# A change to a kernel

A Trainium2 kernel in raw Bass. Each change is traced through the code before it is run; then its result is given, and at the end why.

## The inputs

From the reference program:

~~~python
kernel_name = 'mk_vit_tower_d2_tok_img768_r4_2d0731'
~~~

The reference program's inputs, by name, type and shape:

~~~text
x: float32 [64, 3, 112, 112]
L0_tok_ln1_g: float32 [768]
L0_tok_ln1_b: float32 [768]
L0_tok_W: float32 [768, 192]
L0_tok_b: float32 [192]
L0_tok_ln2_g: float32 [192]
L0_tok_ln2_b: float32 [192]
L0_attn_W_qkv: float32 [192, 576]
L0_attn_b_qkv: float32 [576]
L0_attn_W_proj: float32 [192, 192]
L0_attn_b_proj: float32 [192]
L0_attn_W_gp: float32 [192, 49]
L0_attn_alpha: float32 [1]
L0_ffn_f_know: float32 [128, 192, 128]
L0_ffn_r_know: float32 [128, 128, 192]
L0_ffn_W_fk: float32 [192, 64]
L0_ffn_b_fk: float32 [64]
L0_ffn_W_rk: float32 [192, 64]
L0_ffn_b_rk: float32 [64]
L0_ffn_emb_fk: float32 [128, 64]
L0_ffn_emb_rk: float32 [128, 64]
L1_attn_qkv_w: float32 [576, 192]
L1_attn_qkv_b: float32 [576]
L1_attn_proj_w: float32 [192, 192]
L1_attn_proj_b: float32 [192]
L1_attn_temperature: float32 [1]
L1_ffn_switch_w: float32 [192, 8]
L1_ffn_switch_b: float32 [8]
L1_ffn_w1: float32 [8, 192, 768]
L1_ffn_b1: float32 [8, 768]
L1_ffn_w2: float32 [8, 768, 192]
L1_ffn_b2: float32 [8, 192]
~~~

## The kernel

This version passes the check below. Parts that the changes do not touch are left out, as marked.

~~~python
import itertools
import math
from contextlib import ExitStack
import concourse.bass as bass
from concourse import mybir
ALU = mybir.AluOpType
ACT = mybir.ActivationFunctionType
AX = mybir.AxisListType
F32 = mybir.dt.float32
I32 = mybir.dt.int32
U32 = mybir.dt.uint32
BF16 = mybir.dt.bfloat16
P = 128
# ... lines 14 to 16 left out
TILES = -(-TOKENS // P)
# ... lines 18 to 30 left out
EXPERTS = 8
HIDDEN = 768
CAPACITY = int(1.25 * TOKENS / EXPERTS)
EXPERT_SLOTS = -(-CAPACITY // P) * P
MOE_SLOTS = EXPERTS * EXPERT_SLOTS
# ... lines 36 to 53 left out
class Program:
# ... lines 55 to 66 left out
    def sem(self, name):
        self.of_stage.append(self.nc.alloc_semaphore(name))
        return self.of_stage[-1]
    def stage(self, build, *args):
        self.of_stage = []
        build(self.nc, self, *args)
        for sem in self.cleared:
            self.nc.release_semaphore(sem)
        nums = sorted(sem.num for sem in self.of_stage)
# ... lines 76 to 105 left out
def set_constants(pool, m):
# ... lines 107 to 113 left out
    pool.affine_select(out=m.ident[:, :], in_=m.ident[:, :], compare_op=ALU.not_equal, fill=1.0,
                       base=0, pattern=[[-1, P]], channel_multiplier=1).then_inc(s["c_ident"], 1)
def load_later(sp, m, a):
# ... lines 117 to 134 left out
    for dst, src in ((m.w_switch[:, :, :], a["L1_ffn_switch_w"].rearrange("(h q) n -> q h n", h=2)),
                     (m.r_switch[:, :], row_to_all(a["L1_ffn_switch_b"], EXPERTS)),
# ... lines 137 to 156 left out
def rstd_of_variance(pool, m, mv, rstd, now, n, sem, before):
    pool.tensor_scalar(rstd[:, now], mv[:, now, 1], EPS, None, ALU.add).then_inc(sem, 1)
    pool.wait_ge(sem, before + 1)
    pool.tensor_tensor(rstd[:, now], rstd[:, now], m.minus_half[:, 0:n], ALU.pow).then_inc(sem, 1)
    pool.wait_ge(sem, before + 2)
# ... lines 162 to 174 left out
class Embeddings:
    def __init__(self, p, m, bank):
        self.m, self.bank = m, bank
        self.step, self.pstep, self.turned, self.taken = [p.sem("emb_" + n) for n in ("step", "pstep", "turned", "taken")]
# ... lines 179 to 195 left out
    def take(self, dve):
        dve.wait_ge(self.turned, 1)
        dve.tensor_copy(self.m.emb_t[:, :], self.bank[:, 0:P]).then_inc(self.taken, 1)
# ... lines 199 to 207 left out
def front(nc, p, m, a):
    s = m.sems
    for n in ("c_tok", "c_rows", "c_emb", "c_ident"):
        s[n] = p.sem(n)
    s["c_x"] = [p.sem(f"c_x{g}") for g in range(TURNS)]
    (folded, means_ready, bias_ready, centre_ready, x_part, x_stats, x_step, turned, xt_ready, y_ready, y_scaled, y_part, y_stats, y_step, centred,
     shifted, part, stats, passed, spread) = [p.sem("tok_" + n) for n in (
# ... lines 215 to 231 left out
    qk = GroupProjection(p, m, ln.lifted, [n % 4 if late[n] else 7 for n in range(len(late))])
    with nc.Block() as block:
# ... lines 234 to 239 left out
        def _(dve):
# ... lines 241 to 299 left out
            emb.take(dve)
# ... lines 301 to 347 left out
        def _(act):
            def lift(t):
# ... lines 350 to 352 left out
                act.activation(m.xt_patches[t % 2][:, 0:4 * P], xt_ps[t % 2][0][:, :], ACT.Copy)
                act.activation(m.xt_patches[t % 2][:, 4 * P:6 * P], xt_ps[t % 2][1][:, 0:2 * P], ACT.Copy).then_inc(xt_ready, 1)
            load_token_rows(act, m, a)
            lift(0)
            for slot in range(TILES + LN_LAG + 1):
# ... lines 358 to 361 left out
                for c, o in pieces[slot]:
                    qk.take(act, c, o)
# ... lines 364 to 405 left out
class LayerNorm:
    def __init__(self, p, m, name, stats, banks=(5, 6, 7)):
        self.m, self.stats = m, stats
        self.banks = list(itertools.islice(itertools.cycle(banks), TILES))
        self.rstd_step, self.xn_ready, self.turned, self.lifted = [p.sem(f"{name}_{n}") for n in (
            "rstd_step", "xn_ready", "turned", "lifted")]
# ... lines 412 to 425 left out
    def turn_tile(self, pe, t):
        m, taken = self.m, self.banks[0:t]
        pe.wait_ge(self.xn_ready, t + 1)
        if self.banks[t] in taken:
            pe.wait_ge(self.lifted, t - taken[::-1].index(self.banks[t]))
# ... lines 431 to 437 left out
    def lift_tile(self, act, t):
        m = self.m
        act.wait_ge(self.turned, t + 1)
        act.activation(m.xt[:, :, t * P:(t + 1) * P],
                       m.bank[self.banks[t]][0:DH, 0:2 * P].rearrange("q (c n) -> q c n", c=2),
                       ACT.Copy).then_inc(self.lifted, 1)
# ... lines 444 to 449 left out
class Projection:
# ... lines 451 to 453 left out
    def __init__(self, p, m, name, w, bias, loaded):
        self.m, self.w, self.bias, self.loaded = m, w, bias, loaded
        self.ready, self.out = [p.sem(f"{name}_{n}") for n in ("ready", "out")]
# ... lines 457 to 468 left out
    def take(self, act, c, n, bank):
        m, o = self.m, self.HALVES[n]
        at = QSTRIDE - SEQ + c * self.PER * QSTRIDE
        act.wait_ge(self.ready, 4 * c + n + 1)
        if o < 2:
            out = m.q1[:, o, at:at + self.PER * QSTRIDE].rearrange("q (i k) -> q i k", k=QSTRIDE)[:, :, 0:SEQ]
            got = bank[0:DH, 0:self.N].rearrange("q (i k) -> q i k", k=SEQ)
        else:
            out, got = m.k1[:, o - 2, c * self.N:(c + 1) * self.N], bank[0:DH, 0:self.N]
        act.activation(out, got, ACT.Identity, bias=self.bias[:, o:o + 1]).then_inc(self.out, 1)
class GroupProjection:
    PER = 8
    N = PER * SEQ
    def __init__(self, p, m, lifted, banks):
        self.m, self.lifted, self.banks = m, lifted, banks
        self.ready, self.out, self.scaled = [p.sem("qk0_" + n) for n in ("ready", "out", "scaled")]
# ... lines 485 to 493 left out
    def spread(self, act, c):
        m = self.m
        for h in range(2):
            act.activation(m.kg[:, c, h, :, SEQ:2 * SEQ], m.w_gp[:, h, :].unsqueeze(1).broadcast_to([DH, self.PER, SEQ]), ACT.Copy)
    def product(self, pe, c, o):
# ... lines 499 to 501 left out
        pe.wait_ge(self.lifted, self.tiles_of(c))
# ... lines 503 to 509 left out
    def take(self, act, c, o):
        m = self.m
        if c == 0 and o == 0:
            act.wait_ge(self.scaled, 1)
            act.wait_ge(m.sems["c_attn0"], m.n_attn0)
        act.wait_ge(self.ready, 4 * c + o + 1)
        got = self.bank(c, o)
        if o < 2:
            act.activation(m.qd[:, c, o, :], got, ACT.Identity, bias=m.b_qk0[:, o:o + 1]).then_inc(self.out, 1)
        else:
            act.activation(m.kg[:, c, o - 2, :, 0:SEQ], got.rearrange("q (i k) -> q i k", k=SEQ),
                           ACT.Identity, bias=m.b_qk0[:, o:o + 1], scale=SCALE).then_inc(self.out, 1)
def group_attention(nc, p, m):
    s = m.sems
    (scores_ready, peaks, lowered, exp_ready, sums, inverses, probs_ready, v_ready, v_out, groups_turned, groups_out,
     group_ready, mixed, weights_ready, weights_turned, weights_out, heads_ready, heads_out, gate, cleared) = [
        p.sem("a0_" + n) for n in (
# ... lines 527 to 531 left out
    with ExitStack() as mem:
# ... lines 533 to 555 left out
        with nc.Block() as block:
# ... lines 557 to 703 left out
            def _(act):
                act.wait_ge(s["c_attn0"], m.n_attn0)
                act.activation(a_col[:, 0:1], m.alpha[:, :], ACT.Exp, scale=-1.0).then_inc(gate, 1)
                def lift_weights(g):
# ... lines 708 to 710 left out
                    act.activation(weights_t[:, :], T[:, 2 * P:4 * P], ACT.Copy).then_inc(weights_out, 1)
# ... lines 712 to 716 left out
                def lift_groups(g):
# ... lines 718 to 720 left out
                    act.activation(groups_t[:, :], T[:, 0:2 * P], ACT.Copy).then_inc(groups_out, 1)
                def lift_heads(g):
                    act.wait_ge(heads_ready, g + 1)
                    images = m.at[:, :, 8 * g * SEQ:8 * (g + 1) * SEQ].rearrange("q c (k h b) -> q c k h b", k=2, h=2)
                    for half in range(2):
                        for c in range(2):
                            ins = act.activation(
                                images[:, c, :, half, :],
                                O[half][0:DH, c * 4 * SEQ:(c + 1) * 4 * SEQ].rearrange("q (k b) -> q k b", k=2), ACT.Copy)
# ... lines 730 to 739 left out
def output_projection(nc, p, m, name, heads, w, r_bias):
    ready, with_bias, added, part, aggregated, stats, passed = [p.sem(f"{name}_{n}") for n in (
# ... lines 742 to 787 left out
def route(nc, p, m):
    (z_ready, z_out, logits_ready, top, index, shifted, exp_done, mark, four_set, hot, hot_turned, hot_out, less, e4, dsum,
     denom, inverse, passed) = [p.sem("route_" + n) for n in (
# ... lines 791 to 793 left out
    stored = p.sem("route_stored")
    with ExitStack() as mem:
# ... lines 796 to 806 left out
        with nc.Block() as block:
# ... lines 808 to 839 left out
            def _(act):
# ... lines 841 to 845 left out
                def tile(g, b):
# ... lines 847 to 853 left out
                    for r in range(2):
                        act.wait_ge(hot_turned, 2 * t + r + 1)
                        act.activation(m.chosen[r][:, bass.ds(t * P, P)], m.bank[4 + 2 * r + b][:, 0:P],
                                       ACT.Copy).then_inc(hot_out, 1)
# ... lines 858 to 901 left out
class ProjectionBias:
    def __init__(self, p, m):
        self.m = m
        self.ready, self.scaled = [p.sem("pb_" + n) for n in ("ready", "scaled")]
# ... lines 906 to 922 left out
class SlotOrder:
    GROUPS = TILES // GROUP
    BANKS = (2, 3, 4, 5, 6)
    def __init__(self, p, m, r, area, sb):
        self.m, self.r = m, r
        (self.cleared, self.counted, self.step, self.incl_ready, self.masked, self.turned, self.zmax, self.split,
         self.hot, self.placed, self.table_read, self.begun_ready, self.steps_ready, self.stepped, self.listed, self.spread, self.before_ready,
         self.found) = [
            p.sem(f"order{r}_" + n) for n in (
# ... lines 932 to 939 left out
        self.before = area(2 * P).rearrange("q (a n) -> q a n", a=2)
# ... lines 941 to 1062 left out
class Windows:
    LAG = 3
    def __init__(self, nc, p, m, r, name, rows, weights, parts, kh, kp, oh, op, slots, product, stepped, first=None):
# ... lines 1066 to 1068 left out
        self.w_ready = first.w_ready if first else [p.sem(f"{name}_w_ready{i}") for i in range(W_RING)]
        used = lambda n, ring: [len(range(i, n, ring)) if first else 0 for i in range(ring)]
        self.w_used, self.x_used, self.o_used = used(STEPS, W_RING), used(SLOT_TILES, X_RING), used(SLOT_TILES, O_RING)
        self.turned, self.xt_out, self.padded, self.o_ready, self.o_out, self.back, self.rows_out = [
            p.sem(f"{name}_" + n) for n in ("turned", "xt_out", "padded", "o_ready", "o_out", "back", "rows_out")]
# ... lines 1074 to 1121 left out
    def lift(self, act, t):
        m = self.m
        act.wait_ge(self.turned, t + 1)
        act.activation(self.slots[:, :, t * P:(t + 1) * P],
                       m.bank[t % 2][0:self.kp, 0:self.kh * P].rearrange("q (h n) -> q h n", h=self.kh), ACT.Copy)\
# ... lines 1127 to 1173 left out
    def lift_back(self, act, t):
# ... lines 1175 to 1178 left out
        act.activation(self.o[:, t % O_RING, :], m.bank[6 + t % 2][:, 0:self.n], ACT.Copy).then_inc(self.rows_out, 1)
def neuron_layers(nc, p, m, a):
# ... lines 1181 to 1187 left out
    cleared, reordered = p.sem("feat_cleared"), p.sem("feat_reordered")
# ... lines 1189 to 1283 left out
class FeatureSums:
    def __init__(self, p, m, sent):
        self.m, self.sent = m, sent
        self.loaded = [p.sem(f"sums_loaded{g}") for g in range(TURNS)]
        self.weighted, self.halved, self.summed, self.stored = [p.sem("sums_" + n) for n in (
# ... lines 1289 to 1320 left out
class SparseAttention:
# ... lines 1322 to 1325 left out
    def __init__(self, p, m, area, after_xn):
        self.m = m
        names = ("k_blocks", "scores_ready", "scores_out", "top1", "rest1", "top2", "rest2", "top3", "lowered", "exp_ready",
                 "masked", "kept_ready", "summed", "inverse", "scaled", "cleared", "v_ready", "v_cleared", "v_blocks",
                 "probs_turned", "probs_out", "heads_ready", "heads_out", "passed")
        (self.k_blocks, self.scores_ready, self.scores_out, self.top1, self.rest1, self.top2, self.rest2, self.top3,
         self.lowered, self.exp_ready, self.masked, self.kept_ready, self.summed, self.inverse, self.scaled, self.cleared,
         self.v_ready, self.v_cleared, self.v_blocks, self.probs_turned, self.probs_out, self.heads_ready, self.heads_out,
         self.passed) = [
            p.sem("a1_" + n) for n in names]
# ... lines 1336 to 1352 left out
    def scores(self, pe, t, projected):
# ... lines 1354 to 1356 left out
        if t:
            pe.wait_ge(self.scores_out, t)
# ... lines 1359 to 1410 left out
    def clear(self, pool):
        for x in self.kept:
            pool.memset(x[:, :, SEQ:SLOT], 0.0).then_inc(self.cleared, 1)
        pool.memset(self.m.at1[:, :, TOKENS:PADDED], 0.0).then_inc(self.cleared, 1)
# ... lines 1415 to 1432 left out
    def select(self, dve, t):
# ... lines 1434 to 1443 left out
        dve.wait_ge(self.scores_out, t + 1).then_inc(self.passed, 1)
# ... lines 1445 to 1477 left out
    def set_values(self, act):
        m = self.m
        act.activation(m.values, m.zeros[:, 0:1].broadcast_to([P, self.V_RING * self.HB * self.PART]), ACT.Copy)\
            .then_inc(self.v_cleared, 1)
        act.wait_ge(self.v_cleared, 1)
    def lift_scores(self, act, t):
# ... lines 1484 to 1487 left out
        for c in range(2):
            ins = act.activation(self.sc[t % 2][:, c * self.HB:(c + 1) * self.HB, :],
                                 self.S[(2 * t + c) % 3][:, 0:self.KEYS].rearrange("q (h k) -> q h k", h=self.HB), ACT.Copy)
        ins.then_inc(self.scores_out, 1)
# ... lines 1492 to 1494 left out
    def spread_values(self, act, a):
# ... lines 1496 to 1498 left out
        for e in range(2):
            q = slice(e * SLOT, (e + 1) * SLOT)
            ins = act.activation(self.vb[q, a % self.V_RING, :, e * HEAD:(e + 1) * HEAD],
                                 self.V[q, 0:DH].rearrange("q (j d) -> q j d", j=self.HB), ACT.Copy)
        ins.then_inc(self.v_blocks, 1)
    def lift_probs(self, act, t):
        act.wait_ge(self.probs_turned, t + 1)
        act.wait_ge(self.heads_ready, t)
        act.activation(self.pt[:, 0:4, :], self.PT[0][:, :].rearrange("q (j n) -> q j n", j=4), ACT.Copy)
        act.activation(self.pt[:, 4:6, :], self.PT[1][:, 0:2 * P].rearrange("q (j n) -> q j n", j=2), ACT.Copy)\
            .then_inc(self.probs_out, 1)
    def lift_heads(self, act, t):
        n = min(P, TOKENS - t * P)
        act.wait_ge(self.heads_ready, t + 1)
        act.activation(self.m.at1[:, :, t * P:t * P + n],
                       self.O[0:DH, :].rearrange("q (c n) -> q c n", c=2)[:, :, 0:n], ACT.Copy)\
            .then_inc(self.heads_out, 1)
class SideBanks:
    def __init__(self, m):
        self.banks, self.emptied, self.taken = (m.bank[3], m.bank[7]), [], 0
    def fill(self, pe, sem, count):
        n = len(self.emptied)
        if n >= 2:
            pe.wait_ge(*self.emptied[n - 2])
        self.emptied.append((sem, count))
        return self.banks[n % 2]
    def take(self):
        self.taken += 1
        return self.banks[(self.taken - 1) % 2]
class RestoredTokens:
    CHUNKS = IMAGES // Projection.PER
    def __init__(self, p, m, side, planes, rows):
        self.m, self.side, self.planes, self.xn = m, side, planes, rows
        self.loaded = [p.sem(f"comb_loaded{u}") for u in range(2)]
        (self.step, self.summed, self.part, self.stats, self.rstd_step, self.xn_ready, self.turned, self.lifted, self.passed) = [
            p.sem("comb_" + n) for n in ("step", "summed", "part", "stats", "rstd_step", "xn_ready", "turned", "lifted", "passed")]
        self.qk = Projection(p, m, "qk1", m.w_qkv1, m.b_qk1, (m.sems["c_qkv1"], 16))
    @staticmethod
    def tiles_of(c):
        return range(3 * c + 1 if c else 0, 3 * c + 4)
    def load(self, sp, u):
        if u >= 2:
            sp.wait_ge(self.summed, u - 1)
        loaded, parts = self.loaded[u % 2], self.m.rk_parts
        n = min(P, TOKENS - u * P)
        planes = parts[4 * u * P:4 * (u * P + n), :].rearrange("(q k) n -> q k n", k=4)
        at = 0
        for place in self.planes[u % 2]:
            k = place.shape[1] // D
            for q in range(0, P, n):
                sp.dma_start(place[q:q + n, :].rearrange("q (k n) -> q k n", k=k), planes[:, at:at + k, :]).then_inc(loaded, 16)
            at += k
    def landed(self, u):
        full = 16 * len(self.planes[u % 2]) * (u // 2 + 1)
        return full + 16 if u == TILES - 1 else full
    def sum(self, dve, u):
        m, h = self.m, self.m.h[:, u, :]
        planes = [place[:, i:i + D] for place in self.planes[u % 2] for i in range(0, place.shape[1], D)]
        dve.wait_ge(self.loaded[u % 2], self.landed(u))
        for k in range(4):
            ins = dve.scalar_tensor_tensor(h, planes[k], m.w4[:, u, 1, k:k + 1], h, ALU.mult, ALU.add)
            if k < 3:
                ins.then_inc(self.step, 1)
                dve.wait_ge(self.step, 3 * u + k + 1)
        ins.then_inc(self.summed, 1)
    def statistics(self, dve, c):
        m, now = self.m, self.tiles_of(c)
        dve.wait_ge(self.summed, now[-1] + 1).then_inc(self.passed, 1)
        if c:
            dve.wait_ge(self.stats, c)
        for j, t in enumerate(now):
            ins = dve.bn_stats(m.bn[:, 6 * j:6 * j + 6], m.h[:, t, :])
        ins.then_inc(self.part, 1)
        dve.wait_ge(self.part, c + 1).then_inc(self.passed, 1)
        for j, t in enumerate(now):
            ins = dve.bn_aggr(m.mv2[:, t, :], m.bn[:, 6 * j:6 * j + 6])
        ins.then_inc(self.stats, 1)
    def rstd(self, pool, c):
        m, now = self.m, self.tiles_of(c)
        pool.wait_ge(self.stats, c + 1)
        rstd_of_variance(pool, m, m.mv2, m.rstd2, slice(now[0], now[-1] + 1), len(now), self.rstd_step, 2 * c)
    def normalise(self, dve, c):
        m = self.m
        dve.wait_ge(self.rstd_step, 2 * c + 2)
        for t in self.tiles_of(c):
            if t >= 3:
                dve.wait_ge(self.turned, t - 2)
            dve.tensor_scalar(self.xn[t % 3], m.h[:, t, :], m.mv2[:, t, 0:1], m.rstd2[:, t:t + 1], ALU.subtract, ALU.mult)\
                .then_inc(self.xn_ready, 1)
    def turn(self, pe, t):
        bank = self.side.fill(pe, self.lifted, t + 1)
        pe.wait_ge(self.xn_ready, t + 1)
        for c in range(2):
            mm = pe.transpose(bank[0:DH, c * P:(c + 1) * P], self.xn[t % 3][:, c * DH:(c + 1) * DH], self.m.ident[:, :])
        mm.then_inc(self.turned, 1)
    def lift(self, act, t):
        act.wait_ge(self.turned, t + 1)
        act.activation(self.m.xt[:, :, t * P:(t + 1) * P],
                       self.side.take()[0:DH, 0:2 * P].rearrange("q (c n) -> q c n", c=2), ACT.Copy).then_inc(self.lifted, 1)
    def project(self, pe, c, n):
        bank = self.side.fill(pe, self.qk.out, 4 * c + n + 1)
        pe.wait_ge(self.lifted, self.tiles_of(c)[-1] + 1)
        self.qk.product(pe, c, n, bank)
    def take(self, act, c, n):
        self.qk.take(act, c, n, self.side.take())
class AttendedTokens:
    GROUPS = ((0, 5), (5, 5), (10, 5), (15, 5), (20, 3), (23, 2))
    MORE = 18
    def __init__(self, p, m, side, heads_out, got, row, more, summed):
        self.m, self.side, self.heads_out, self.got, self.summed = m, side, heads_out, got, summed
        self.row = [row if t < self.MORE else more[t % len(more)] for t in range(TILES)]
# ... lines 1610 to 1618 stand in the diff
        m, bank = self.m, self.side.fill(pe, self.taken, t + 1)
        pe.wait_ge(self.heads_out, t + 1)
        for h in range(2):
            mm = pe.matmul(bank[:, 0:D], m.at1[:, h, t * P:(t + 1) * P], m.w_proj1[:, h, :], start=(h == 0), stop=(h == 1))
        mm.then_inc(self.ready, 1)
    def take(self, act, t):
        act.wait_ge(self.ready, t + 1)
        if t:
            act.wait_ge(self.added, t)
        act.activation(self.got, self.side.take()[:, 0:D], ACT.Copy).then_inc(self.taken, 1)
    def bias(self, pool, t, read):
        pool.wait_ge(read, t + 1)
        pool.tensor_tensor(self.m.h[:, t, :], self.m.h[:, t, :], self.m.r_bproj1[:, :], ALU.add).then_inc(self.biased, 1)
    def add(self, pool, t):
        pool.wait_ge(self.taken, t + 1)
        pool.wait_ge(self.biased, t + 1)
        pool.tensor_tensor(self.m.h[:, t, :], self.m.h[:, t, :], self.got, ALU.add).then_inc(self.added, 1)
    def statistics(self, dve, t):
        m = self.m
        dve.wait_ge(self.added, t + 1)
        if t:
            dve.wait_ge(self.stats, t)
        dve.bn_stats(m.bn[:, 64:70], m.h[:, t, :]).then_inc(self.part, 1)
        dve.wait_ge(self.part, t + 1)
        dve.bn_aggr(m.mv[:, t, :], m.bn[:, 64:70]).then_inc(self.stats, 1)
    def rstd(self, pool, g):
        m, (t0, n) = self.m, self.GROUPS[g]
        now = slice(t0, t0 + n)
        pool.wait_ge(self.stats, t0 + n)
        rstd_of_variance(pool, m, m.mv, m.rstd, now, n, self.rstd_step, 2 * g)
        pool.tensor_tensor(m.less_mean[:, now], m.mv[:, now, 0], m.rstd[:, now], ALU.mult).then_inc(self.less, 1)
        pool.wait_ge(self.less, 2 * g + 1)
        pool.tensor_scalar(m.less_mean[:, now], m.less_mean[:, now], -1.0, None, ALU.mult).then_inc(self.less, 1)
    def normalise(self, act, t):
        m = self.m
        act.wait_ge(self.less, 2 * self.group_of(t) + 2)
        if t == self.MORE:
            act.wait_ge(self.summed, TILES)
        if self.reused[t]:
            act.wait_ge(self.turned, self.reused[t])
        act.activation(self.row[t], m.h[:, t, :], ACT.Identity, bias=m.less_mean[:, t:t + 1], scale=m.rstd[:, t:t + 1])\
            .then_inc(self.xn_ready, 1)
    def turn(self, pe, t):
        bank = self.side.fill(pe, self.lifted, t + 1)
        pe.wait_ge(self.xn_ready, t + 1)
        for c in range(2):
            mm = pe.transpose(bank[0:DH, c * P:(c + 1) * P], self.row[t][:, c * DH:(c + 1) * DH], self.m.ident[:, :])
        mm.then_inc(self.turned, 1)
    def lift(self, act, t):
        act.wait_ge(self.turned, t + 1)
# ... lines 1669 to 1683 stand in the diff
        at[0] += n
        assert at[0] <= TILES * D
        return m.tail[:, at[0] - n:at[0]]
    after_xn = m.tail[:, TILES * D + 2 * PADDED:SLOT_COLS]
    attend = SparseAttention(p, m, area, after_xn)
    new = [[i for i in images_of(t) if first_tile(i) == t] for t in range(TILES)]
    chunks = range(RestoredTokens.CHUNKS)
    AHEAD, BEHIND = 8, 2
    norm_round = {}
    for t0, n in AttendedTokens.GROUPS:
        for t in range(t0, t0 + n):
# ... lines 1695 to 1701 stand in the diff
        planes = [[m.arena[:, m.after_values:m.after_values + 4 * D]],
                  [m.spare[:, HEADS // 2 * P:HEADS // 2 * P + 2 * D],
                   m.ring[:, 12 * D + 2 * SparseAttention.K_RING * SparseAttention.KEYS:][:, 0:2 * D]]]
        rows = [after_xn[:, HEADS * SLOT + i * D:HEADS * SLOT + (i + 1) * D] for i in range(3)]
        restored = RestoredTokens(p, m, side, planes, rows)
        more = [planes[0][0][:, i * D:(i + 1) * D] for i in range(4)]
        attended = AttendedTokens(p, m, side, attend.heads_out, extra[:, 0:D], extra[:, D:2 * D], more, restored.summed)
        projected = restored.qk.out
        gaps = p.sem("comb_gaps")
        with nc.Block() as block:
            @block.sync
            def _(sp):
                for u in range(TILES):
                    restored.load(sp, u)
            @block.tensor
            def _(pe):
                for t in restored.tiles_of(0):
                    restored.turn(pe, t)
                for n in range(4):
                    restored.project(pe, 0, n)
                pe.wait_ge(gaps, 1)
                pe.wait_ge(m.sems["c_moe"], m.n_moe)
                attend.scores(pe, 0, projected)
                for t in rounds:
                    if t + 1 < TILES:
                        attend.scores(pe, t + 1, projected)
                    for i in new[t][0:1] if t < TILES else ():
                        attend.values(pe, i)
                    if t in (TILES - 1, TILES):
                        attend.turn_probs(pe, t - 1)
                        attend.heads(pe, t - 1)
                    for c in chunks[1:]:
                        if t == 3 * c - 3:
                            for x in restored.tiles_of(c):
                                restored.turn(pe, x)
                        if 0 <= t - (3 * c - 3) < 2:
                            for n in range(2):
                                restored.project(pe, c, 2 * (t - (3 * c - 3)) + n)
                    if 0 <= t - BEHIND < TILES:
# ... lines 1741 to 1746 stand in the diff
                        attend.values(pe, i)
                    if 1 <= t < TILES - 1:
                        attend.turn_probs(pe, t - 1)
                        attend.heads(pe, t - 1)
            @block.gpsimd
            def _(pool):
                restored.qk.clear_gaps(pool).then_inc(gaps, 1)
                attend.clear(pool)
                restored.rstd(pool, 0)
                restored.rstd(pool, 1)
                for i in new[0]:
                    attend.block(pool, i, projected)
                for t in rounds:
                    if t + 1 < TILES:
                        for i in new[t + 1]:
                            attend.block(pool, i, projected)
                    if 1 <= t <= TILES:
                        attend.keep(pool, t - 1)
                    if t < TILES:
                        attend.lower(pool, t)
                        attended.bias(pool, t, restored.xn_ready)
                    for c in chunks[2:]:
                        if t == 3 * c - 4:
                            restored.rstd(pool, c)
                    for g, (t0, n) in enumerate(AttendedTokens.GROUPS):
                        if t == t0 + n + 3:
                            attended.rstd(pool, g)
                    if 1 <= t <= TILES:
                        attend.scale(pool, t - 1)
                    if 0 <= t - BEHIND < TILES:
                        attended.add(pool, t - BEHIND)
            @block.vector
            def _(dve):
                for t in restored.tiles_of(0):
                    restored.sum(dve, t)
                restored.statistics(dve, 0)
                restored.sum(dve, 4)
                restored.normalise(dve, 0)
                restored.sum(dve, 5)
                restored.sum(dve, 6)
                restored.statistics(dve, 1)
                restored.sum(dve, 7)
                restored.normalise(dve, 1)
                for t in rounds:
                    if t < TILES:
                        attend.select(dve, t)
                    if t == TILES:
                        attend.sum(dve, t - 1)
                        attend.invert(dve, t - 1)
                    if t + AHEAD < TILES:
                        restored.sum(dve, t + AHEAD)
                    for c in chunks[2:]:
                        if t == 3 * c - 5:
                            restored.statistics(dve, c)
                        if t == 3 * c - 4:
                            restored.normalise(dve, c)
                    if 0 <= t - BEHIND - 1 < TILES:
                        attended.statistics(dve, t - BEHIND - 1)
            @block.scalar
            def _(act):
                act.dma_start(m.w_qkv1[:, :, :], a["L1_attn_qkv_w"].rearrange("(h q) n -> q h n", h=2))\
                    .then_inc(m.sems["c_qkv1"], 16)
                attend.set_values(act)
                for t in restored.tiles_of(0):
                    restored.lift(act, t)
                for n in range(4):
                    restored.take(act, 0, n)
                attend.lift_scores(act, 0)
                for t in rounds:
                    if t < TILES:
                        attend.exps(act, t)
                    if t + 1 < TILES:
                        attend.lift_scores(act, t + 1)
                    for i in new[t][0:1] if t < TILES else ():
                        attend.spread_values(act, i)
                    if t in (TILES - 1, TILES):
                        attend.lift_probs(act, t - 1)
                        attend.lift_heads(act, t - 1)
                    for c in chunks[1:]:
                        if t == 3 * c - 3:
                            for x in restored.tiles_of(c):
                                restored.lift(act, x)
                        if 0 <= t - (3 * c - 3) < 2:
                            for n in range(2):
                                restored.take(act, c, 2 * (t - (3 * c - 3)) + n)
                    if 0 <= t - BEHIND < TILES:
                        attended.take(act, t - BEHIND)
# ... lines 1834 to 1841 stand in the diff
                        attend.lift_probs(act, t - 1)
                        attend.lift_heads(act, t - 1)
def route_experts(nc, p, m):
    s = m.sems
    names = ("step", "less", "exp_ready", "spread", "turned", "rows_out", "enough", "over_ready",
             "valued", "back_turned", "counted", "before_ready")
    step, less, exp_ready, spread, turned, rows_out, enough, over_ready, valued, back_turned, \
        counted, before_ready = [p.sem("moe_" + n) for n in names]
    at = [0]
    def area(n):
        at[0] += n
        assert at[0] <= 6 * COLS
        return m.arena[:, at[0] - n:at[0]]
    E = EXPERTS
    C = P // E
    by_expert = lambda x: x.rearrange("q (t e) -> q t e", e=E)
    logits, probs, first = [by_expert(area(TILES * E)) for _ in range(3)]
    equal_all = by_expert(area(2 * C * E))
    equal = equal_all[:, 0:TILES, :]
    halves_q = area(2 * P).rearrange("q (u e c) -> q u e c", u=2, e=E)
    low, total, route = [area(TILES) for _ in range(3)]
    spread_q = area(TILES * P).rearrange("q (t e c) -> q t e c", t=TILES, e=E)
    rows, above_all = [area(PADDED) for _ in range(2)]
    halves, above, level, run = [area(2 * P) for _ in range(4)]
    lo, thr, count, over, room, level_at, part, before = [area(1) for _ in range(8)]
    value_all = area(2 * C)
    value = value_all[:, 0:TILES]
    BANKS = -(-TILES // 4)
    T8 = [P, TILES, E]
    with nc.Block() as block:
        @block.tensor
        def _(pe):
            pe.wait_ge(spread, 1)
            for t in range(TILES):
                mm = pe.transpose(m.bank[t // 4][:, (t % 4) * P:(t % 4 + 1) * P],
                                  spread_q[:, t, :, :].rearrange("q e c -> q (e c)"), m.ident[:, :])
                mm.then_inc(turned, 1)
            pe.wait_ge(rows_out, 1)
            for u in range(2):
                mm = pe.transpose(m.bank[0][:, u * P:(u + 1) * P], halves_q[:, u, :, :].rearrange("q e c -> q (e c)"),
                                  m.ident[:, :])
            mm.then_inc(turned, 1)
            for n in range(ROUNDS):
                pe.wait_ge(enough, n + 1)
                pe.matmul(m.bank[7][:, 0:1], m.group_ones[:, :], over, start=True, stop=True).then_inc(over_ready, 1)
            for n, weights in enumerate((m.group_ones, m.group_before, m.group_before)):
                pe.wait_ge(counted, n + 1)
                pe.matmul(m.bank[7][:, 0:1], weights[:, :], count, start=True, stop=True).then_inc(before_ready, 1)
            pe.wait_ge(valued, 1)
            for u in range(2):
                mm = pe.transpose(m.bank[0][:, u * P:(u + 1) * P], level[:, u * P:(u + 1) * P], m.ident[:, :])
            mm.then_inc(back_turned, 1)
        @block.gpsimd
        def _(pool):
            pool.tensor_copy(m.rows[:, :, MEAN], m.mv[:, :, 0])
            pool.tensor_copy(m.rows[:, :, RSTD], m.rstd[:, :])
            pool.tensor_scalar(m.rows[:, :, LEFT], m.pair_id[:, :, 0], -0.25, float(TOKENS), ALU.mult, ALU.add)
            pool.wait_ge(spread, 1)
            pool.tensor_copy(m.rows[:, :, PROB], m.prob_max[:, :])
        @block.scalar
        def _(act):
            act.wait_ge(less, 1)
            act.activation(probs, probs, ACT.Exp).then_inc(exp_ready, 1)
            for b in range(BANKS):
                n = min(4, TILES - 4 * b) * P
                act.wait_ge(turned, min(4 * b + 4, TILES))
                act.activation(rows[:, 4 * b * P:4 * b * P + n], m.bank[b][:, 0:n], ACT.Copy).then_inc(rows_out, 1)
            act.wait_ge(turned, TILES + 1)
            act.activation(halves, m.bank[0][:, 0:2 * P], ACT.Copy).then_inc(rows_out, 1)
        @block.vector
        def _(dve):
            n = [0]
            def then(ins):
                ins.then_inc(step, 1)
                n[0] += 1
                dve.wait_ge(step, n[0])
            dve.wait_ge(s["c_moe"], m.n_moe)
            then(dve.tensor_tensor(logits, m.logits,
                                   m.r_switch[:, :].unsqueeze(1).broadcast_to(T8), ALU.add))
            then(dve.reduce_max(low, logits, AX.X))
            dve.tensor_tensor(probs, logits, low.unsqueeze(2).broadcast_to(T8), ALU.subtract).then_inc(less, 1)
# ... lines 1923 to 1976 left out
def experts(nc, p, m, a, out):
    sent, stored, based = p.software["moe_sent"][0], p.software["ex_stored"], m.sems["out_stored"]
    s = m.sems
    x_ready, w_ready = [[p.sem(f"ex_{n}{u}") for u in range(k)] for n, k in (("x_ready", 3), ("w_ready", 2))]
    bias_ready, base_ready, xn_ready = [p.sem("ex_" + n) for n in ("bias_ready", "base_ready", "xn_ready")]
    normed, turned, xt_out, h_ready, h_out, o_ready, with_bias, o_out = [p.sem("ex_" + n) for n in (
# ... lines 1983 to 1997 left out
    r_down = area(P, EXPERTS * D)
    w1_dram = a["L1_ffn_w1"].rearrange("e (h q) n -> e q h n", h=2)
    w2_dram = a["L1_ffn_w2"].rearrange("e (f q) n -> e q f n", q=P)
    with nc.Block() as block:
        @block.sync
        def _(sp):
# ... lines 2004 to 2018 left out
            sp.dma_start(r_down, row_to_all(a["L1_ffn_b2"].rearrange("e d -> (e d)"), EXPERTS * D)).then_inc(bias_ready, 16)
# ... lines 2020 to 2027 left out
            for e in range(2, EXPERTS):
                weights(e)
                if e + 1 < EXPERTS:
                    tokens(e + 1)
        @block.gpsimd
        def _(pool):
# ... lines 2034 to 2038 left out
            for e in range(EXPERTS):
# ... lines 2040 to 2044 left out
            for u in range(2):
                pool.wait_ge(stored[u], 16 * ST * EXPERTS // 2)
        @block.tensor
        def _(pe):
# ... lines 2049 to 2079 left out
            for e in range(EXPERTS):
                up(e)
                if e + 1 < EXPERTS:
# ... lines 2083 to 2085 left out
        def _(act):
# ... lines 2087 to 2089 left out
            for e in range(EXPERTS):
# ... lines 2091 to 2097 left out
        def _(dve):
# ... lines 2099 to 2136 left out
            for e in range(EXPERTS):
                if e + 1 < EXPERTS:
                    lift_x(e + 1)
                if e + 2 < EXPERTS:
# ... lines 2141 to 2144 left out
def build(nc, a, out):
    with ExitStack() as ctx:
# ... lines 2147 to 2149 left out
        m.bank = [p.bank(f"bank{i}") for i in range(8)]
# ... lines 2151 to 2172 left out
        m.at1 = m.arena[0:DH, n:n + 2 * PADDED].rearrange("q (h n) -> q h n", h=2)
# ... lines 2174 to 2191 left out
        m.w_switch = p.sb("w_switch", [DH, 2, EXPERTS])
        m.r_switch = p.sb("r_switch", [P, EXPERTS])
        m.b_up = p.sb("b_up", [P, EXPERTS, HIDDEN // P])
# ... lines 2195 to 2200 left out
        m.out_row = p.sb("out_row", [P, EXPERTS, EXPERT_SLOTS // P], U32)
# ... lines 2202 to 2221 left out
        m.logits = m.index4[:, :, :, :].rearrange("q t r k -> q t (r k)")
# ... lines 2223 to 2253 left out
def _layouts(inputs):
    import numpy as np
    a = {n: np.ascontiguousarray(v) for n, v in inputs.items()}
    grid, side = 7, 16
    patches = a["x"].reshape(IMAGES, 3, grid, side, grid, side).transpose(0, 2, 4, 3, 5, 1)
# ... lines 2259 to 2265 left out
    a["L1_ffn_b1"] = a["L1_ffn_b1"].reshape(EXPERTS, HIDDEN // P, P).transpose(2, 0, 1)
# ... lines 2267 to 2273 left out
    per_expert = P // EXPERTS
# ... lines 2275 to 2291 left out
~~~

## The check

Each version is built for the chip and then run in the instruction-level simulator with its race detector on. The run must end, and the outputs must be finite and agree with the reference within bounds. A version can fail by a data race, a semaphore race, a deadlock, NaN or inf, wrong values, a read of memory that it has not written, or a refusal by the build. The simulator fills memory that was never written with NaN and refuses most reads of bytes that still belong to an earlier tile.

## Change 1, to the kernel above

~~~diff
--- before.py
+++ after.py
@@ -1610,9 +1610,10 @@
         self.reused = [t if t < self.MORE else max(0, t - len(more) + 1) if t >= self.MORE + len(more) else 0
                        for t in range(TILES)]
         (self.ready, self.taken, self.biased, self.added, self.part, self.stats, self.rstd_step, self.less, self.xn_ready,
-         self.turned, self.lifted, self.switched, self.logits_out) = [p.sem("proj1_" + n) for n in (
+         self.turned, self.lifted, self.switched) = [p.sem("proj1_" + n) for n in (
              "ready", "taken", "biased", "added", "part", "stats", "rstd_step", "less", "xn_ready", "turned", "lifted",
-             "switched", "logits_out")]
+             "switched")]
+        self.logits = m.bank[0]
     def group_of(self, t):
         return [g for g, (t0, n) in enumerate(self.GROUPS) if t0 <= t < t0 + n][0]
     def project(self, pe, t):
@@ -1669,15 +1670,15 @@
         act.activation(self.m.at1[:, :, t * P:(t + 1) * P],
                        self.side.take()[0:DH, 0:2 * P].rearrange("q (c n) -> q c n", c=2), ACT.Copy).then_inc(self.lifted, 1)
     def switch(self, pe, t):
-        m, bank = self.m, self.side.fill(pe, self.logits_out, t + 1)
+        m = self.m
         pe.wait_ge(self.lifted, t + 1)
         for h in range(2):
-            mm = pe.matmul(bank[:, 0:EXPERTS], m.at1[:, h, t * P:(t + 1) * P], m.w_switch[:, h, :],
+            mm = pe.matmul(self.logits[:, t * EXPERTS:(t + 1) * EXPERTS], m.at1[:, h, t * P:(t + 1) * P], m.w_switch[:, h, :],
                            start=(h == 0), stop=(h == 1))
         mm.then_inc(self.switched, 1)
-    def take_logits(self, act, t):
-        act.wait_ge(self.switched, t + 1)
-        act.activation(self.m.logits[:, t, :], self.side.take()[:, 0:EXPERTS], ACT.Copy).then_inc(self.logits_out, 1)
+    def take_logits(self, act):
+        act.wait_ge(self.switched, TILES)
+        act.activation(self.m.logits, self.logits[:, 0:TILES * EXPERTS].rearrange("q (t e) -> q t e", e=EXPERTS), ACT.Copy)
 def restored_attention(nc, p, m, a):
     at = [0]
     def area(n):
@@ -1695,7 +1696,8 @@
             norm_round[t] = t0 + n + 4 + (t - t0) // 2
     rounds = range(max(norm_round.values()) + 1)
     normed = lambda t: [x for x in range(TILES) if norm_round[x] == t]
-    switched = lambda t: [x for x in range(TILES) if norm_round[x] + (norm_round[x] < TILES) == t]
+    SWITCH = TILES + 1
+    switched = lambda t: [x for x in range(TILES) if max(norm_round[x], SWITCH) == t]
     with ExitStack() as mem:
         extra = mem.enter_context(nc.sbuf_tensor("comb_extra", [P, 2 * D], F32))
         side = SideBanks(m)
@@ -1741,6 +1743,8 @@
                         attended.project(pe, t - BEHIND)
                     for x in normed(t):
                         attended.turn(pe, x)
+                    if t == SWITCH:
+                        pe.wait_ge(attend.scores_out, TILES)
                     for x in switched(t):
                         attended.switch(pe, x)
                     for i in new[t][1:] if t < TILES else ():
@@ -1834,8 +1838,8 @@
                     for x in normed(t):
                         attended.normalise(act, x)
                         attended.lift(act, x)
-                    for x in switched(t):
-                        attended.take_logits(act, x)
+                    if t == rounds[-1]:
+                        attended.take_logits(act)
                     for i in new[t][1:] if t < TILES else ():
                         attend.spread_values(act, i)
                     if 1 <= t < TILES - 1:
~~~

### Trace

1. The diff, hunk by hunk.
   - `AttendedTokens.__init__`: semaphore `logits_out` goes from both the tuple and the name list. `self.logits = m.bank[0]` is new.
   - `switch`: the matmul destination moves from a side bank (3 or 7) to bank 0, columns `t * EXPERTS:(t + 1) * EXPERTS`. The `side.fill` call and its wait go.
   - `take_logits`: 25 small ACT copies become one, after `switched >= TILES`, with no increment and no `side.take`.
   - `SWITCH = TILES + 1`; `switched(t)` uses `max(norm_round[x], SWITCH)`.
   - PE: at round `SWITCH`, a wait for `attend.scores_out >= TILES`.
   - ACT: `take_logits` is called once, at `rounds[-1]`.

2. Constants. `GROUPS` covers 5+5+5+5+3+2 = 25 tiles, so `TILES` = 25 and `SWITCH` = 26. The printed line `norm_round[t] = t0 + n + 4 + (t - t0) // 2` gives tiles 0-4: 9,9,10,10,11; 5-9: 14,14,15,15,16; 10-14: 19,19,20,20,21; 15-19: 24,24,25,25,26; 20-22: 27,27,28; 23-24: 29,29. `rounds` is 0..29. `switched(26)` holds tiles 0-19, `switched(27)` 20 and 21, `switched(28)` 22, `switched(29)` 23 and 24. That is 25 calls, each tile once and in ascending order, so `switched` reaches exactly 25.

3. Names. The tuple ends `turned, lifted, switched`, 12 targets, and the name list has 12 strings. `logits_out` was used only in `switch` and `take_logits`, both rewritten. `m.bank` is set in `build` and already used by `SideBanks`. This closes.

4. Do the side banks still pair up? `fill` and `take` each keep a count, and the k-th fill must match the k-th take. PE per round: restored turns, restored projections, `attended.project(t-2)`, then `turn` of the normed tiles. ACT per round: restored lifts, restored takes, `attended.take(t-2)`, then `lift` of the normed tiles. Both orders agree once the switch entries leave both lists. Round 9 on PE is project(7), turn(0), turn(1); on ACT take(7), lift(0), lift(1). Each fill still waits on the emptying of the fill two before it, which is the previous owner of the same bank. The parity stays matched.

5. Who else uses bank 0 when PE writes it? The definitions of `self.S`, `PT`, `V` and `O` are left out. The scores go through `self.S[(2 * t + c) % 3]`, so bank 0 is probably one of three. Last score read: `lift_scores(24)` in ACT round 23, raising `scores_out` to 25. The new wait covers exactly that. Could bank 0 instead be `O`, `V` or `PT`? PE round 26 first issues `attended.project(24)`, which does `pe.wait_ge(self.heads_out, t + 1)` with 25. `heads_out` becomes 25 on the last `lift_heads(24)` in ACT round 25. Earlier on that queue are `lift_probs(24)` and all `spread_values`, and the Trainium skill (the PSUM page) gives ScalarE a strict FIFO queue. So the ACT readers of any attention bank are behind it too. From round 26 PE issues only project(24), turns and switches; the restored work ends with c = 7 at rounds 18 and 19. Bank 0 has no other user then.

6. Does DVE read a PSUM bank late? `select` waits for `scores_out`, whose producer copies the scores into `self.sc`, and probabilities for tile 24 must pass DVE `sum` and `invert` and Pool `scale` before `turn_probs(24)`, so anything DVE did with scores lies behind `heads_out` 25. Later DVE statistics work on `m.h`, `m.bn` and `m.mv`, all SBUF. No bank conflict is left there.

7. Written bits. Each tile issues h = 0 with `start` true and h = 1 with `stop`. Tile 1's start clears the bits of all of bank 0, tile 0's columns included. Does that lose tile 0's logits? The Trainium skill (the PSUM page) says that `first_mm` clears bits and not data, and that unwritten bytes keep their data. Each group is complete before the next begins on the one PE queue, since h = 1 follows h = 0 of the same tile directly. No group is open when the bits are cleared. The sums survive.

8. Size and reads. Tile 0 writes columns 0:8, tile 12 writes 96:104, tile 24 writes 192:200. The final read is 0:200, 800 bytes of a 2 KiB bank, every column written with all 128 partitions (`at1` slice of 128 columns as the stationary side). `rearrange("q (t e) -> q t e", e=8)` gives [128, 25, 8]. `m.logits` is the `index4` view, which `route_experts` already pairs with `T8 = [P, TILES, E]`. Copying fp32 PSUM to SBUF is legal on ScalarE.

9. Are the `at1` inputs still intact at the later switch? Tile 0 is lifted in round 9 and now read in round 26. Writers of `m.at1`: `clear` (padding, at the start), `lift_heads(t)` in round t+1 (24 in round 25), and `attended.lift(t)`. Each writes its own tile's columns: `lift_heads(24)` writes 64 columns from 3072, while tile 0 occupies 0:128. For tile 24 the lift in round 29 is last. Could the planes in `m.arena` overlap `at1`? They are loaded while attention heads are held in `at1`, and `more` reuses plane 0 from tile 18, when late heads and earlier lifted tiles still sat in `at1`. The exact offsets are left out, but row 18 is normalised in round 24 and head tile 24 is written in round 25, so an overlap would depend on one not seen in print. `SparseAttention`'s own buffers already coexist with head tiles 0-24. No printed line writes an old tile's columns between rounds 9 and 26.

10. Waits for `at1` and weights. `switch(x)` keeps `pe.wait_ge(self.lifted, t + 1)`. `w_switch` is covered by `pe.wait_ge(m.sems["c_moe"], m.n_moe)` before the rounds.

11. Deadlock at round 26. PE: project(24), turn(19), wait `scores_out` 25 (met in ACT round 23), switches 0-19, the last needing `lifted` 20. ACT round 26: take(24) needs `ready` 25 and `added` 24 (Pool round 25), normalise(19), lift(19) needing `turned` 20, which PE issued before the switches. ACT waits for no switch in this round. Round 29: PE turn(23), turn(24), switch(23), switch(24); the fill for turn(24) waits for `lifted` 23, from round 28. ACT lifts 23 and 24 and only then waits for `switched` 25. No cycle.

12. The removed waits. Old ACT waits on `switched` and old PE waits on `logits_out` also held engines back. Does some buffer lean on them? Reuse of `self.row` is guarded by `turned` through `self.reused`, `got` by `added`, side banks by `taken`, `lifted` or `qk.out`. `lift(t)` overwrites `at1` after `turned` t+1, and PE issued project(t) before that turn; PE matmuls complete in order. None names the removed semaphore.

13. The final copy has no increment, and DVE in `route_experts` reads `m.logits` waiting only on `c_moe`. Is it ordered? Before the change the copy for tile 24 incremented `logits_out`, but no fill followed to wait for it, so the order already came from the end of the block. In the same way `pool.tensor_copy(m.rows[:, :, PROB], ...)` ends Pool's block without an increment. A bare copy differs from the old one only in an increment that nobody consumed, so the block boundary must be what orders both. The Trainium skill does not describe that boundary.

14. Weighing. No fault was found. The riskiest new access is PE's first write to bank 0 in round 26 against the last score reads; `pe.wait_ge(attend.scores_out, TILES)` closes it, with project(24)'s `heads_out` wait behind it. Remaining doubt sits in the left-out bank table and the unincremented last copy. The forecast is that the version passes.

Verdict before the run: it passes the check (chance of passing: 92 in 100).

### Result

The version passed the check. It also gave the right result on a Trainium2 chip.

## Why change 1 passed

A near version deadlocked:

~~~text
DeadlockException: Deadlock detected!
simulate(): machine quiescent with 8 timeline(s) still parked — deadlock:
  The program has branches, so an instruction said to be still to come may never run.
  Core 0: PE is stuck at I-24590 (EventSemaphore, just before kernel.py:1676): a1_scores_out (Sem161) is 25 and must be >= 50. Everything found on this core that adds to it has run; ACT I-28569 (Activation, kernel.py:1489) is the last in program order.
[cut]
~~~

From that version to this one:

~~~diff
--- before.py
+++ after.py
@@ -1745,5 +1745,5 @@
                         attended.turn(pe, x)
                     if t == SWITCH:
-                        pe.wait_ge(attend.scores_out, 2 * TILES)
+                        pe.wait_ge(attend.scores_out, TILES)
                     for x in switched(t):
                         attended.switch(pe, x)
~~~

The riskiest point is PE's first write to bank 0 in round 26. The scores use `self.S[(2 * t + c) % 3]`, whose bank table is left out, so bank 0 being one of them is likely rather than shown. `pe.wait_ge(attend.scores_out, TILES)` keeps the write behind the last score copy. In `lift_scores` the increment stands after the loop over `c`, so it fires once a tile and ends at 25.

The near version assumed one increment per half. It waited for `2 * TILES` = 50, and its message says `a1_scores_out` "is 25 and must be >= 50", with every increment found already run. PE stops before the first switch. That run shows only that the count must be reachable. A version without the wait is not run, and `project(24)` already waits for `heads_out` 25, raised later on the same ACT queue.

Packing 25 results into one bank holds by a rule of the Trainium skill's PSUM page: `first_mm` clears written bits, not data. Each tile's pair of matmuls finishes its group before the next `start`, so earlier logits stay. The single copy reads 200 columns after `switched` reaches 25. Side-bank fills and takes lose 25 entries each and the rest come in the same order on PE and ACT, so their pairing holds.

The trace in hindsight. The forecast was right. Step 5 decided it, with steps 4, 7 and 11 closing the side banks, the written bits and the waits.

Step 9 is false in "row 18 is normalised in round 24": 15 + 5 + 4 + 3 // 2 gives 25. Step 4's "Round 9 on PE is project(7), turn(0), turn(1)" omits restored turns 13, 14, 15 and two restored projections; ACT takes them in the same order.

Steps 5 and 6 rest on the left-out bank table and most of `select`, step 9 on arena offsets, step 10 on which load raises `c_moe`, step 13 on the block boundary. The simulator pass settles these for the checked build; the chip run shows only a right result.

To carry over. When a wait is added for a PSUM bank taken over from another user, count the increments of its semaphore by where `then_inc` stands relative to the loop. When several accumulation groups share that bank and a quadrant of it, check that each ends before the next `start`.
